# A change to a kernel

A Trainium2 kernel in raw Bass. Each change is traced through the code before it is run; then its result is given, and at the end why.

## The inputs

From the reference program:

~~~python
kernel_name = 'mk_metaformer_d2_conv_nhwc768_r4_f30307'
~~~

The reference program's inputs, by name, type and shape:

~~~text
x: float32 [4, 32, 32, 192]
L0_conv_qkv_w: float32 [576, 192]
L0_conv_qkv_b: float32 [576]
L0_conv_proj_w: float32 [192, 192]
L0_conv_proj_b: float32 [192]
L0_conv_rel_pos_h: float32 [63, 16]
L0_conv_rel_pos_w: float32 [63, 16]
L0_ffn_gate_w: float32 [8, 192]
L0_ffn_gate_bank: float32 [8, 192, 384]
L0_ffn_up_bank: float32 [8, 192, 384]
L0_ffn_down_bank: float32 [8, 384, 192]
L1_conv_qkv_w: float32 [576, 192]
L1_conv_qkv_b: float32 [576]
L1_conv_proj_w: float32 [192, 192]
L1_conv_proj_b: float32 [192]
L1_conv_rel_pos_h: float32 [63, 16]
L1_conv_rel_pos_w: float32 [63, 16]
L1_ffn_ln1_g: float32 [192]
L1_ffn_ln1_b: float32 [192]
L1_ffn_in_w: float32 [576, 192]
L1_ffn_in_b: float32 [576]
L1_ffn_out_w: float32 [192, 192]
L1_ffn_out_b: float32 [192]
L1_ffn_mlp_w1: float32 [192, 768]
L1_ffn_mlp_b1: float32 [768]
L1_ffn_mlp_w2: float32 [768, 192]
L1_ffn_mlp_b2: float32 [192]
L1_ffn_ln2_g: float32 [192]
L1_ffn_ln2_b: float32 [192]
L1_ffn_gate_w: float32 [4, 192]
L1_ffn_gate_b: float32 [4]
L1_ffn_exp_w1: float32 [4, 192, 768]
L1_ffn_exp_b1: float32 [4, 768]
L1_ffn_exp_w2: float32 [4, 768, 192]
L1_ffn_exp_b2: float32 [4, 192]
~~~

## The kernel

This version passes the check below. Parts that the changes do not touch are left out, as marked.

~~~python
from contextlib import ExitStack
import numpy as np
import concourse.bass as bass
from concourse import mybir
F32 = mybir.dt.float32
F16 = mybir.dt.float16
U32 = mybir.dt.uint32
ALU = mybir.AluOpType
ACT = mybir.ActivationFunctionType
AX = mybir.AxisListType
B, SIDE, C, NH, HD = 4, 32, 192, 12, 16
L = SIDE * SIDE
T = B * L
P = 128
TILES = T // P
CHUNK = 512
C0, C1 = P, C - P
GROUPS = 3
GH = NH // GROUPS
GW = GH * HD
KT = L // P
QSIDE = SIDE // 2
Q = QSIDE * QSIDE
PAIRS = B * NH // 2
RING = 3
HALF, HALVES = C // 2, 2 * B
R_REL = 0
R_QK = 64
R_MAX = 96
R_LOW = 97
R_END = R_LOW + HD
QUARTERS = 4
def ts(i, n):
    return bass.ts(i, n)
class Pool:
# ... lines 36 to 64 left out
    def sb(self, name, width, dt=F32, parts=P):
        return self.stack.enter_context(self.nc.sbuf_tensor(f"{self.name}_{name}", [parts, width], dt))
    def ps(self, name, width=CHUNK):
        return self.stack.enter_context(self.nc.psum_tensor(f"{self.name}_{name}", [P, width], F32))
    def sem(self, name):
        s = self.stack.enter_context(self.nc.semaphore(f"{self.name}_{name}"))
        self.sems.append(s)
        return s
# ... lines 73 to 79 left out
def layer_norm(nc, name, src, eps, stats, turned_to, ident, gain=None, shift=None, parts=None):
    with Pool(nc, name) as m:
# ... lines 82 to 89 left out
        with nc.Block() as block:
            @block.vector
            def _(dve):
# ... lines 93 to 119 left out
                if parts is not None:
                    xa_hi, xa_lo, xb = parts
# ... lines 122 to 131 left out
            def _(act):
                act.wait_ge(s_chain, VAR)
                act.activation(std[:, :], var[:, :], ACT.Sqrt).then_inc(s_std, 1)
                with act.Fori(0, TILES // 8) as it:
                    for u in range(2):
                        act.wait_ge(s_turned, it * 2 + (u + 3))
                        cols = ts(it * 2 + u, CHUNK)
                        for k, (tile, n) in enumerate(((t0[u], C0), (t1[u], C1))):
# ... lines 140 to 143 left out
                            if parts is not None:
                                act.activation(parts[2 * k][0:n, cols], tile[0:n, :], ACT.Identity,
                                               bias=bias, scale=scale).then_inc(s_hi, 1)
                        act.wait_ge(s_f32, it * 4 + (2 * u + 2))
                        if parts is not None:
# ... lines 149 to 162 left out
def front(nc, name, src, eps, stats, parts, ident, vt, w, scratch, kept, by_x=None, spare=None, load=None, back=None, hidden=None):
    rel = "rel_h" in w
    xa_hi, xa_lo, xb = parts
# ... lines 166 to 171 left out
    past = kept["past"]
    kept["past"] += 1
    with Pool(nc, name) as m:
# ... lines 175 to 187 left out
        raw_c, ch, cl = m.sb("rawc", W, parts=64), m.sb("ch", W, F16, parts=64), m.sb("cl", W, F16, parts=64)
        ones = m.sb("ones", CHUNK, F16, parts=64)
# ... lines 190 to 207 left out
        s_rel, s_rhi, s_rlo = m.sem("rel"), m.sem("rhi"), m.sem("rlo")
        if rel:
            raw = [m.sb(f"raw{k}", 2 * SIDE - 1, parts=GW) for k in range(2)]
            tab = [m.sb(f"tab{k}", REACH, parts=GW) for k in range(2)]
            th = [m.sb(f"th{k}", REACH, F16) for k in range(2)]
            tl = [m.sb(f"tl{k}", REACH, F16) for k in range(2)]
            own = m.sb("own", GH, parts=GW)
        vt4 = vt[:, :].rearrange("p (a k f) -> p a k f", a=PAIRS, k=KT)
# ... lines 216 to 221 left out
        def values_to(t):
            return vt4[:, NH // 2 * (t // KT):NH // 2 * (t // KT + 1), t % KT, :]
# ... lines 224 to 229 left out
        def store_qk(queue, b, g, s, done):
            for part, buf in enumerate((high, low)):
                queue.dma_start(scratch["qk"][s, heads_of(b, g), part, :, :],
                                buf[s * GW:(s + 1) * GW, g * T + b * L:g * T + (b + 1) * L]).then_inc(done, 16)
        def store_rel(queue, g, k, b, half, part, bufs):
            rows = scratch["rel"][k, heads_of(b, g), half, part]
            queue.dma_start(rows.rearrange("h r n -> r h n"),
                            bufs[k][g][C1 * half:C1 * (half + 1), b * L:(b + 1) * L]
                            ).then_inc(kept["rel"][k][g], 16)
        with nc.Block() as block:
            @block.sync
            def _(sp):
                if load:
                    for b in range(B):
                        sp.dma_start(src[:, b * KT * C:(b + 1) * KT * C].rearrange("p (t f) -> p t f", t=KT),
                                     load["x"][b * L:(b + 1) * L, :].rearrange("(t p) f -> p t f", p=P)
# ... lines 246 to 250 left out
                for half in range(2):
                    rows = slice(C1 * half, C1 * (half + 1))
                    sp.dma_start(raw_b[rows, 0:2 * C], w["wqk"][C0:C, :]).then_inc(s_w, 16)
                    sp.dma_start(raw_b[rows, 2 * C:W], w["wv"][C0:C, :]).then_inc(s_w, 16)
# ... lines 255 to 540 left out
            def _(act):
# ... lines 542 to 616 left out
                for g in range(GROUPS):
                    for k in range(2):
# ... lines 619 to 621 left out
                        if g == 2:
                            act.wait_ge(kept["qk"][k], 256 * (past + 1))
# ... lines 624 to 652 left out
def attention(nc, name, vt, rel, scratch, hot, ident16, by_pool, res, wo, bo, stats=None, room=None, spots=None, spare=None,
              ctx=None, kept=None):
    with Pool(nc, name) as m:
        versions = QUARTERS if rel else 1
        xh = ctx[0] if ctx else m.sb("x0", HALVES * L, F16, parts=HALF)[:, :]
        ka = [m.sb(f"ka{u}", 2 * L, F16) for u in range(2)]
        xl = ctx[1] if ctx else m.sb("x1", HALVES * L, F16, parts=HALF)[:, :]
        turns = kept["past"]
        def projected(queue):
            for part in kept["qk"]:
                queue.wait_ge(part, 256 * turns if rel else 256 * (turns - 1) + 128)
            if not rel:
                queue.wait_ge(kept["keys"], 2 * 16 * B * GROUPS)
                return
            for part in kept["rel"]:
                queue.wait_ge(part[0], 256 * turns)
        LOW = P // 2
        CHUNK_ROWS = ((0, 0), (1, LOW))
        qa = room or [m.sb(f"qa{u}", 2 * L, F16) for u in range(RING)]
        ka += [m.sb(f"ka{u}", 2 * L, F16) for u in range(2, RING)]
        halves = 2 if rel else 1
        RANK = 64 if rel else 3 * HD
        qm = [m.sb(f"qm{u}", halves * L, F16) for u in range(RING)]
        km = [m.sb(f"km{u}", L, F16) for u in range(RING)]
        vs = [m.sb(f"vs{u}", 2 * KT * 32) for u in range(RING)]
        osb = [m.sb(f"o{u}", CHUNK) for u in range(RING)]
        pr = [[m.sb(f"p{h}{k}", L) for k in range(2)] for h in range(2)]
        mx = m.sb("mx", 2 * KT * 2)
        m16, turned = m.sb("m16", 32, F16), m.sb("turned", 32, F16)
        mrow = [m.sb(f"mrow{u}", P, F16, parts=2 * KT) for u in range(RING)]
        z, rz = m.sb("z", 64, parts=HALF), m.sb("rz", 64, parts=HALF)
        num, inv = ([spare[0:HALF, k * L:(k + 1) * L] for k in range(2)] if spare is not None else
                    [m.sb(f"t{k}", L, parts=HALF)[:, :] for k in range(2)])
        pw = m.sb("pw", 2 * C, parts=HALF)
        pwh, pwl = (m.sb(n, 2 * C, F16, parts=HALF) for n in ("pwh", "pwl"))
        bias = m.sb("bias", C)
        s_rz = m.sem("rz")
        by_sync = {k: m.sem(f"{k}sync") for k in ("z", "rzst", "numinv")}
        past = by_pool["past"]
        by_pool["past"] += HALVES - 1
        s_mul, s_xh, s_x = m.sem("mul"), m.sem("xh"), m.sem("x")
        s_mul7, s_xh7, s_x7 = ([m.sem(f"{n}{c}") for c in range(2)] for n in ("mullast", "xhlast", "xlast"))
        s_pw, s_pwh, s_pwl, s_bias = m.sem("pw"), m.sem("pwh"), m.sem("pwl"), m.sem("bias")
        s_y, s_add, s_bn = m.sem("y"), m.sem("add"), m.sem("bn")
        heads = scratch["o"].rearrange("a (h c r) n -> (a h) c r n", h=2, c=2)
        zheads = scratch["rz"].rearrange("(h c) n -> h (c n)", c=2)
        sps = [m.ps(f"s{h}", L) for h in range(2)]
        mps = [m.ps(f"m{k}") for k in range(3)]
        ops = m.ps("o")
        wide = mps + [t[:, c * CHUNK:(c + 1) * CHUNK] for t in sps for c in range(2)]
        s_ones, s_flag = m.sem("ones"), m.sem("flag")
        s_ld = [m.sem(f"ld{u}") for u in range(RING)]
        s_lm = [m.sem(f"lm{u}") for u in range(RING)]
# ... lines 706 to 713 stand in the diff
        MAXES = 2 * 2 * KT
        ONES = RING if rel else 3 * RING
        def queries(h, version, first, count):
            at = (h * versions + version) * L + first
            return slice(at, at + count)
        def place(it, u, j):
            return it * (NH // 2) + (u - (B * NH // 2 - RING) * j)
        def load(sp, pair, u):
            heads = bass.ds(pair * 2, 2)
            for base in (R_QK,) if rel else (0, LOW):
                for part, row in ((0, base), (1, base + HD), (0, base + R_LOW - R_QK)):
                    sp.dma_start(ka[u][row:row + HD, :].rearrange("p (h n) -> p h n", h=2),
                                 scratch["qk"][1, heads, part, :, :].rearrange("h r n -> r h n")).then_inc(s_ld[u], 16)
            if not rel:
                for c, base in CHUNK_ROWS:
                    cols = slice(c * CHUNK, (c + 1) * CHUNK)
                    for part, row in ((0, base), (0, base + HD), (1, base + R_LOW - R_QK)):
                        sp.dma_start(qa[u][row:row + HD, :].rearrange("p (h n) -> p h n", h=2)[:, :, cols],
                                     scratch["qk"][0, heads, part, :, cols].rearrange("h r n -> r h n")
                                     ).then_inc(s_ld[u], 16)
                return
            for h in range(2):
                head = bass.ds(pair * 2 + h, 1)
                to = qa[u][:, h * versions * L:(h + 1) * versions * L]
                for part, row in ((0, R_QK), (0, R_QK + HD), (1, R_LOW)):
                    src = scratch["qk"][0, head, part, :, :].rearrange("a r n -> (a r) n").unsqueeze(1)
                    sp.dma_start(to[row:row + HD, :].rearrange("p (v n) -> p v n", v=versions),
                                 src.broadcast_to([HD, versions, L])).then_inc(s_ld[u], 16)
                for k in range(2):
                    for half in range(2):
                        row = R_REL + 2 * QSIDE * k
                        src = scratch["rel"][k, head, half].rearrange("a p r n -> (a p r) n").unsqueeze(1)
                        dst = to[row:row + 2 * QSIDE, :].rearrange("p (u s n) -> p u s n", u=2, s=2)
                        dst = dst[:, half, :, :] if k == 0 else dst[:, :, half, :]
                        sp.dma_start(dst, src.broadcast_to([2 * QSIDE, 2, L])).then_inc(s_ld[u], 16)
        def load_maxima(sp, pair, u):
            for h in range(2):
                head = bass.ds(pair * 2 + h, 1)
                base = 64 * h
                sp.dma_start(km[u][base:base + HD, :],
                             scratch["qk"][1, head, 0, :, :].rearrange("a r n -> (a r) n")).then_inc(s_lm[u], 16)
                src = scratch["qk"][0, head, 0, :, :].rearrange("a r n -> (a r) n").unsqueeze(1)
                sp.dma_start(qm[u][base:base + HD, :].rearrange("p (v n) -> p v n", v=halves),
                             src.broadcast_to([HD, halves, L])).then_inc(s_lm[u], 16)
                if not rel:
                    continue
                src = scratch["rel"][0, head, :, 0].rearrange("a v r n -> (a r) v n")
                sp.dma_start(qm[u][base + HD:base + 2 * HD, :].rearrange("p (v n) -> p v n", v=halves),
                             src).then_inc(s_lm[u], 16)
                for half in range(2):
                    row = base + (2 + half) * HD
# ... lines 765 to 783 stand in the diff
        items, PLAN = [(1, n) for n in range(EARLY, MAXES)] + [(2, n) for n in range(EARLY)], []
        for step in range(1, KT + 1):
            PLAN.append([[items.pop(0) for _ in range(2)] for _ in range(2)])
        assert not items
        USES = [item for steps in PLAN for step in steps for item in step]
        START = [(0, n) for n in range(MAXES)] + [(1, n) for n in range(EARLY)]
        def start_bank(pos):
            return pos % 3 if pos >= len(START) - 3 else pos % 7
        def free(item, pair):
            return s_mx, (pair + item[0]) * MAXES + (item[1] + 1)
        def use_bank(pe, pair, pos, item, u, skip=()):
            started = pair is None
            g = pos if started else len(START) + len(USES) * u + pos
            banks = (pos, pos + 1) if item[1] % 2 == 0 else ()
            if started:
                for b in banks:
                    for before in [p for p in range(b) if start_bank(p) == start_bank(b)][-1:]:
                        pe.wait_ge(*free(START[before], 0))
            else:
                for before in (b - 3 for b in banks):
                    while before >= 0 and USES[before][0] in skip:
                        before -= 3
                    pe.wait_ge(*free(USES[before], pair if before >= 0 else pair - 1))
            bank = wide[start_bank(pos)] if started else mps[g % 3]
            v = (u + item[0]) % RING
            n = item[1]
            h, qi, c = n % 2, n // 4, n // 2 % 2
            rows = slice(64 * h, 64 * h + RANK)
            q0 = (c if rel else 0) * L + qi * P
            ins = pe.matmul(bank[:, :], qm[v][rows, q0:q0 + P], km[v][rows, c * CHUNK:(c + 1) * CHUNK],
                            start=True, stop=True)
# ... lines 815 to 826 stand in the diff
                ins = pe.matmul(sps[h][:, c * CHUNK:(c + 1) * CHUNK], ka[u][rows, kcol],
                                qa[u][rows, queries(h, version, c * CHUNK, CHUNK)], start=True, stop=True)
            ins.then_inc(s_s, 1)
        def weigh(pe, pair, u, kt):
            pe.wait_ge(s_e, pair * 16 + (2 * kt + 2))
            if kt == 0:
                pe.wait_ge(s_vs, pair * 2 + 2)
                pe.wait_ge(s_o, pair + 1)
            for h in range(2):
                for c in range(2):
                    row = 32 * (2 * h + c)
                    ins = pe.matmul(ops[row:row + 32, :], vs[u][:, (h * KT + kt) * 32:(h * KT + kt + 1) * 32],
                                    pr[h][kt % 2][:, c * CHUNK:(c + 1) * CHUNK], start=kt == 0, stop=kt == KT - 1)
            ins.then_inc(s_pv, 1)
        def pe_pair(pe, turn, pair, u, skip=()):
            pos = 0
            def maxima(steps):
                nonlocal pos
                for item in steps:
                    if item[0] not in skip:
                        if item == (2, 0):
# ... lines 848 to 850 left out
            for step in range(1, KT + 1):
                if step < KT:
# ... lines 853 to 863 left out
        def dve_max(dve, pair, n, bank):
# ... lines 865 to 869 left out
            dve.tensor_reduce(m16[:, 0:2 * KT].rearrange("p (h q) -> p h q", h=2),
                              mx[:, :].rearrange("p (q c h) -> p h q c", c=2, h=2),
                              AX.X, ALU.max, negate=True).then_inc(s_m16, 1)
        def turn_maxima(dve, pair):
            dve.wait_ge(s_m16, pair + 2)
            dve.wait_ge(s_qm, 4 * pair)
            dve.transpose(turned[:, :], m16[:, :]).then_inc(s_row, 1)
        def act_row(act, pair, u, block):
            act.wait_ge(s_row, pair + 1)
            act.activation(mrow[u][:, block * 32:(block + 1) * 32], turned[block * 32:block * 32 + 2 * KT, :],
                           ACT.Copy).then_inc(s_qm, 1)
        def dve_pair(dve, pair, u, skip=()):
# ... lines 882 to 887 left out
        def stage_values(pool, pair, u):
            src = vt[:, ts(pair, KT * 2 * HD)].rearrange("p (k f) -> p k f", k=KT)
            for h in range(2):
                dst = vs[u][:, h * KT * 32:(h + 1) * KT * 32].rearrange("p (k f) -> p k f", k=KT)
# ... lines 892 to 894 left out
        def load_sums(queue, i, s):
            queue.dma_start(z[:, :], sums_of(i)).then_inc(s["z"], 16)
            for c in range(2):
                queue.dma_start(num[:, c * CHUNK:(c + 1) * CHUNK], heads[bass.ds(i * (2 * RING), 2 * RING), c, 0:HD, :]
                                ).then_inc(s["numinv"], 16)
        def load_inverses(queue, i, done, s, stored):
            queue.wait_ge(s_rz, done)
            queue.dma_start(scratch["rz"][bass.ds(i * (4 * RING), 4 * RING), :].rearrange("r (q n) -> r q n", n=64),
                            rz[:, :]).then_inc(s["rzst"], 16)
            queue.wait_ge(s["rzst"], stored * 16)
            queue.dma_start(inv, zheads[bass.ds(i * (2 * RING), 2 * RING), :].unsqueeze(1).broadcast_to(
                [2 * RING, HD, L])).then_inc(s["numinv"], 16)
# ... lines 907 to 909 left out
        def project(pe):
            pe.wait_ge(s_pwl, 1)
            pe.wait_ge(s_e, PAIRS * 16)
            for i in range(TILES // 2):
                b = i // (KT // 2)
                if i % (KT // 2) == 0 and b < B - 1:
                    pe.wait_ge(s_x, B + b + 1)
                elif b == B - 1 and i % 2 == 0:
                    pe.wait_ge(s_x, HALVES - 1)
                    pe.wait_ge(s_x7[i % (KT // 2) // 2], 1)
# ... lines 920 to 922 left out
                for t in range(2 * i, 2 * i + 2):
                    out = bank[:, t % 2 * C:(t % 2 + 1) * C]
                    for j in range(2):
                        at = slice((j * B + b) * L + t % KT * P, (j * B + b) * L + (t % KT + 1) * P)
# ... lines 927 to 946 left out
        def scale_last(engine, c):
            cols = slice(c * CHUNK, (c + 1) * CHUNK)
            engine.wait_ge(by_sync["numinv"], 48)
            engine.tensor_tensor(num[:, cols], num[:, cols], inv[:, cols], ALU.mult).then_inc(s_mul7[c], 1)
        def low_last(engine, c):
            cols, at = slice(c * CHUNK, (c + 1) * CHUNK), slice((HALVES - 1) * L + c * CHUNK,
                                                                (HALVES - 1) * L + (c + 1) * CHUNK)
            engine.wait_ge(s_xh7[c], 1)
            engine.tensor_tensor(xl[:, at], num[:, cols], xh[:, at], ALU.subtract).then_inc(s_x7[c], 1)
        yp = [sps[k // 2][:, k % 2 * CHUNK:(k % 2 + 1) * CHUNK] for k in range(4)]
        LAST = PAIRS // RING - 1
        LATE = [()] * (RING - 2) + [(2,), (1, 2)]
        with nc.Block() as block:
            @block.sync
            def _(sp):
                def first_maxima(u):
                    for h in range(2 if rel else 0):
                        sp.dma_start(km[u][64 * h + HD:64 * h + 64, :], spots).then_inc(s_lm[u], 16)
                    if not rel:
                        sp.wait_ge(s_ones, 3 * (u + 1))
                    load_maxima(sp, place(0, u, 0), u)
                def first_load(u):
                    for h in range(2 if rel else 0):
# ... lines 970 to 976 stand in the diff
                    sp.wait_ge(s_s, it * (16 * RING) + 16 * (u + 1 - RING))
                    load(sp, place(it, u, j), u)
                def stored(g):
                    if rel:
                        for part in kept["rel"]:
                            sp.wait_ge(part[g], 256 * turns)
                projected(sp)
                first_maxima(0)
# ... lines 985 to 997 stand in the diff
                for u in range(RING):
                    refill(B - 1, u, False, True)
                with sp.Fori(B, LAST) as it:
                    for u in range(RING):
# ... lines 1002 to 1008 stand in the diff
                load_sums(sp, HALVES - 1, by_sync)
                load_inverses(sp, HALVES - 1, HALVES, by_sync, 1)
            @block.gpsimd
            def _(pool):
                projected(pool)
                for u in range(RING):
                    stage_values(pool, u, u)
                pool.wait_ge(s_pw, 3 * 16)
                for n in range(TILES // 4):
# ... lines 1018 to 1031 stand in the diff
                    for part in kept["rel"] if rel else ():
                        pool.wait_ge(part[GROUPS - 1], 256 * turns)
                    pool.tensor_copy(xh[:, ts(it - 1, L)], num).then_inc(s_xh, 1)
                    pool.wait_ge(s_xh, it)
                    pool.tensor_tensor(xl[:, ts(it - 1, L)], num, xh[:, ts(it - 1, L)], ALU.subtract).then_inc(s_x, 1)
                    pool.wait_ge(s_x, it)
                with pool.Fori(1, B) as it:
# ... lines 1039 to 1044 stand in the diff
            def _(pe):
                pe.wait_ge(s_ones, ONES)
                pe.wait_ge(s_lm[0], 16 * MAX_LOADS + CONST)
                for pos, item in enumerate(START):
                    if item == (1, 0):
                        pe.wait_ge(s_lm[1], 16 * MAX_LOADS + CONST)
                    use_bank(pe, None, pos, item, 0)
                pe.wait_ge(s_mx, MAXES + EARLY - 3)
                pe.wait_ge(s_ld[0], 16 * LOADS + CONST)
                pe.wait_ge(s_flag, 16 * RING * (1 if rel else 2))
                score(pe, 0, 0, 0, 0, first=True)
                score(pe, 0, 0, 1, 0, first=True)
                with pe.Fori(0, LAST) as it:
                    for u in range(RING):
                        pe_pair(pe, it, it * RING + u, u)
                for u in range(RING):
                    pe_pair(pe, LAST, LAST * RING + u, u, LATE[u])
                project(pe)
            @block.vector
            def _(dve):
                projected(dve)
                for u in range(RING):
# ... lines 1067 to 1073 left out
                dve.sem_inc(s_o, 1)
                dve.memset(m16[:, :], 0.0).then_inc(s_m16, 1)
                dve.wait_ge(s_m16, 1)
                for pos, item in enumerate(START):
                    dve_max(dve, item[0], item[1], wide[start_bank(pos)])
                    if item == (0, MAXES - 1):
                        turn_maxima(dve, 0)
                for u in range(RING):
                    dve_pair(dve, u, u)
                    if u == 0:
                        dve.wait_ge(s_pwh, 1)
                        dve.scalar_tensor_tensor(out=pwl[:, :], in0=pw[:, :], scalar=W_SCALE, in1=pwh[:, :],
                                                 op0=ALU.mult, op1=ALU.subtract).then_inc(s_pwl, 1)
                with dve.Fori(1, LAST) as it:
                    for u in range(RING):
                        if u == 1:
                            invert(dve, by_pool, it + past)
                        dve_pair(dve, it * RING + u, u)
                for u in range(RING):
                    if u == 1:
                        invert(dve, by_pool, LAST + past)
                    dve_pair(dve, LAST * RING + u, u, LATE[u])
                for i in range(TILES // 2):
                    if i == 4:
                        invert(dve, by_sync, 1)
                    if i == 8:
                        scale_last(dve, 0)
                        low_last(dve, 0)
                    add(dve, i)
                moments(dve, TILES // 2 - 1)
                dve.wait_ge(s_add, TILES // 2)
            @block.scalar
            def _(act):
                def exp(pair, kt, h):
                    act.wait_ge(s_s, pair * 16 + (2 * kt + h + 1))
                    if kt >= 2:
                        act.wait_ge(s_pv, pair * KT + (kt - 1))
                    act.activation(pr[h][kt % 2][:, :], sps[h][:, :], ACT.Exp).then_inc(s_e, 1)
                def sums(turn, pair, u):
                    act.wait_ge(s_pv, pair * KT + KT)
                    act.wait_ge(s_st[u], (turn + 1) * 16)
                    act.activation(osb[u][:, :], ops[:, :], ACT.Copy).then_inc(s_o, 1)
                def store(pair, u):
                    act.wait_ge(s_o, pair + 2)
                    act.dma_start(scratch["o"][bass.ds(pair, 1)].rearrange("a p n -> (a p) n"),
                                  osb[u][:, :]).then_inc(s_st[u], 16)
                def act_pair(turn, pair, u, first=False, last=False):
                    for kt in range(KT):
                        for h in range(2):
                            exp(pair, kt, h)
                            if kt == ROWS + 1 and not last:
                                for block in (2 * h, 2 * h + 1):
                                    act_row(act, pair + 1, (u + 1) % RING, block)
                        if kt == 0 and not first:
                            sums(turn - (u == 0), pair - 1, (u - 1) % RING)
                        if kt == 1 and not first:
                            store(pair - 1, (u - 1) % RING)
                projected(act)
                for u in range(RING):
                    for row in (R_MAX,) if rel else (R_MAX, R_MAX - R_QK):
                        act.dma_start(ka[u][row:row + 1, :], scratch["one"]).then_inc(s_flag, 16)
                for j in range(2):
                    act.dma_start(pw[:, j * C:(j + 1) * C], wo[j * HALF:(j + 1) * HALF, :]).then_inc(s_pw, 16)
                act.dma_start(bias[:, :], bo.broadcast_to([P, C])).then_inc(s_pw, 16)
                act.wait_ge(s_pw, 3 * 16)
                act.activation(pwh[:, :], pw[:, :], ACT.Identity, scale=W_SCALE).then_inc(s_pwh, 1)
                for block in range(4):
                    act_row(act, 0, 0, block)
                for u in range(RING):
                    act_pair(0, u, u, first=u == 0)
                with act.Fori(1, LAST) as it:
                    for u in range(RING):
                        act_pair(it, it * RING + u, u)
                for u in range(RING):
                    act_pair(LAST, LAST * RING + u, u, last=u == RING - 1)
                sums(LAST, PAIRS - 1, RING - 1)
                store(PAIRS - 1, RING - 1)
                for c in range(2):
                    act.wait_ge(s_mul7[c], 1)
                    act.activation(xh[:, (HALVES - 1) * L + c * CHUNK:(HALVES - 1) * L + (c + 1) * CHUNK],
                                   num[:, c * CHUNK:(c + 1) * CHUNK], ACT.Copy).then_inc(s_xh7[c], 1)
def row_sums(scratch):
    return scratch["o"].rearrange("a (s r) n -> (a s) r n", r=32)[:, HD, :]
E8 = 8
class Gates:
    def __init__(self, m, xt, w, experts, iota, bias=None, b2=None):
        self.xt, self.w, self.experts, self.bias, self.b2 = xt, w, experts, bias, b2
        self.iota = iota.unsqueeze(1).broadcast_to([P, 4, E8])
        self.gw = [m.sb("gw0", 32), m.sb("gw1", 32, parts=C1)]
        self.gb = m.sb("gb", experts) if bias is not None else None
        self.b2s = m.sb("b2", experts * C) if b2 is not None else None
        self.logits, self.value, self.comb, self.scaled = (
# ... lines 1166 to 1294 left out
def feed_forward(nc, name, parts, room, res, blocks, mt, w_up, w_down, ident, gate_bank=None, b_up=None, gate=None,
# ... lines 1296 to 1304 left out
    xa_hi, xa_lo, xb = parts
    assert per_turn * blocks * mt % ring == 0
    with Pool(nc, name) as m:
# ... lines 1308 to 1333 left out
        LAST_BLOCK = (-1, blocks - 1)
        LAST_UNIT = (-1, blocks - 1, mt - 1)
# ... lines 1336 to 1338 left out
        with nc.Block() as block:
# ... lines 1340 to 1376 left out
            def _(pe):
# ... lines 1378 to 1406 left out
                def one_turn(it, first):
                    last = None if first else LAST_BLOCK
                    for c in range(per_turn):
                        for blk in range(blocks):
                            rise(it, c, blk, first)
                            if last is not None:
                                fall(it, *last)
                            last = (c, blk)
# ... lines 1415 to 1423 left out
            def _(act):
# ... lines 1425 to 1441 left out
                def one_turn(it, first):
                    last = None if first else LAST_UNIT
                    for c in range(per_turn):
                        for blk in range(blocks):
# ... lines 1446 to 1450 left out
                            for k in range(mt):
# ... lines 1452 to 1454 left out
                                if gated:
# ... lines 1456 to 1458 left out
                                    if last is not None:
                                        high_part(it, *last)
                                    last = (c, blk, k)
# ... lines 1462 to 1481 left out
            def _(dve):
# ... lines 1483 to 1525 left out
                def one_turn(it, first):
                    last, late = (None, None) if first else (LAST_BLOCK, LAST_UNIT)
                    for c in range(per_turn):
                        steps = gates.steps(dve, it * per_turn + c, res) if gates else []
                        for blk in range(blocks):
# ... lines 1531 to 1550 left out
                            if last is not None:
                                collect(it, *last)
                            while steps and blk == (1 if gated else 0):
                                steps.pop(0)()
                            last = (c, blk)
# ... lines 1556 to 1574 left out
def routed_experts(nc, name, res, rows, room, wide, stats, eps, ident, a, scratch, sent, back, experts, mt, w_gate,
                   gate_bank, w_up, w_down):
    bw, hid = mt * P, experts * mt * P
    BLOCKS = 2 * T // SPAN + experts - 1
# ... lines 1579 to 1587 left out
    with Pool(nc, name) as m:
# ... lines 1589 to 1594 left out
        gw = [m.sb("gw0", experts), m.sb("gw1", experts, parts=C1)]
# ... lines 1596 to 1607 left out
        past = m.sb("past", BLOCKS * experts)
# ... lines 1609 to 1614 left out
        by_pick = rows[:, :].bitcast(F16)[:, 0:PAIR * SLOTS]
# ... lines 1616 to 1620 left out
        done = [rows[:, at + u * 2 * C:at + (u + 1) * 2 * C] for u in range(AHEAD)]
# ... lines 1622 to 1648 left out
        with nc.Block() as block:
            @block.sync
            def _(sp):
# ... lines 1652 to 1668 left out
                for n in range(T // CHUNK):
                    sp.wait_ge(s_norm, 4 * n + 4)
                    sp.dma_start(xn[n * CHUNK:(n + 1) * CHUNK, :].rearrange("(t p) f -> p t f", p=P),
                                 rows[:, n * 4 * C:(n + 1) * 4 * C].rearrange("p (t f) -> p t f", t=4)).then_inc(s_xn, 16)
# ... lines 1673 to 1707 left out
            def _(pe):
# ... lines 1709 to 1717 left out
                for n in range(T // CHUNK):
# ... lines 1719 to 1721 left out
                    for j in range(4):
                        t = 4 * n + j
                        pe.transpose(t0[n % 2][:, j * P:(j + 1) * P], rows[:, t * C:t * C + C0], ident)
                        ins = pe.transpose(t1[n % 2][0:C1, j * P:(j + 1) * P], rows[:, t * C + C0:(t + 1) * C], ident)
# ... lines 1726 to 1865 left out
            def _(dve):
# ... lines 1867 to 1882 left out
                for t in range(TILES):
                    dve.tensor_scalar(rows[:, t * C:(t + 1) * C], res[:, t * C:(t + 1) * C], mean[:, t:t + 1],
# ... lines 1885 to 1954 left out
                link(dve.tensor_tensor(past[:, :].rearrange("p (b e) -> p b e", e=experts),
# ... lines 1956 to 1958 left out
                link(dve.tensor_reduce(owner[:, :], past[:, :].rearrange("p (b e) -> p b e", e=experts), AX.X, ALU.add))
# ... lines 1960 to 1996 left out
def turn(nc, name, src, parts, ident):
    xa_hi, xa_lo, xb = parts
# ... lines 1999 to 2024 left out
                    dve.wait_ge(s_hi, 2 * n + 2)
                    dve.tensor_tensor(xa_lo[:, cols], t0[n % 2][:, :], xa_hi[:, cols], ALU.subtract).then_inc(s_lo, 1)
                    dve.tensor_tensor(xb[C1:P, cols], t1[n % 2][0:C1, :], xb[0:C1, cols],
                                      ALU.subtract).then_inc(s_lo, 1)
def build(nc, a, out, stop=99):
    with ExitStack() as ctx:
        def sb(name, width, dt=F32, parts=P):
            return ctx.enter_context(nc.sbuf_tensor(name, [parts, width], dt))
        x = sb("x", TILES * C)
        y = sb("y", TILES * C)
        vt = sb("vt", TILES * C)
        xt = [sb("xt0", T), sb("xt1", T)]
        ident, ident16 = sb("ident", P), sb("ident16", P, F16)
        iota, cols = sb("iota", 8), sb("cols", 8)
        stats = sb("stats", TILES * 6)
        scratch = {
            "one": a["one"],
            "qk": nc.dram_tensor("qk_parts", [2, B * NH, 2, HD, L], F16, kind="Internal").ap(),
            "rel": nc.dram_tensor("rel_parts", [2, B * NH, 2, 2, QSIDE, L], F16, kind="Internal").ap(),
            "o": nc.dram_tensor("o_sums", [B * NH // 2, P, CHUNK], F32, kind="Internal").ap(),
            "xn": nc.dram_tensor("normed_rows", [T, C], F32, kind="Internal").ap(),
# ... lines 2046 to 2052 stand in the diff
                "keys": ctx.enter_context(nc.semaphore("keys_stored")),
                "const": ctx.enter_context(nc.semaphore("const_by_pool")),
                "rel": [[ctx.enter_context(nc.semaphore(f"rel{k}{g}_stored")) for g in range(GROUPS)] for k in range(2)]}
        idn = ident[:, :]
        def thirds(tile):
            wide = tile[:, :].bitcast(F16)
            return [wide[:, T * k:T * (k + 1)] for k in range(3)]
        parts = thirds(vt)
        hidden = [t[:, :].bitcast(F16) for t in xt]
        room = [t[:, 0:T].bitcast(F16) for t in (xt[0], xt[1], y)]
        stages = []
        first = {"x": a["x"], "ident": a["ident"], "a": a, "ident16": ident16[:, :], "iota": iota[:, :], "cols": cols}
        def conv(l, load=None, back=None):
            w = {k: a[f"{l}_{k}"] for k in ("wqk", "wv", "bias", "rel_h", "rel_w")}
            w["own"] = a["own"]
            halves = [t[:, k * T:(k + 1) * T] for t in hidden for k in range(2)]
            stages.append(lambda: front(nc, l + "qkv", x, 1e-6, stats, halves[0:3], idn, vt, w, scratch, kept,
                                        by_x=thirds(y), spare=hidden, load=load, back=back))
            stages.append(lambda: attention(nc, l + "att", vt, True, scratch, a["hot"], ident16[:, :], by_pool, x, a[f"{l}_wo"],
                                            a[f"{l}_bo"], stats, room, a["spots"], spare=y[:, T:T + 2 * L], kept=kept))
        conv("c0", load=first)
# ... lines 2074 to 2077 left out
        def hidden_qkv():
            with nc.sbuf_tensor("f1_parts", [P, TILES * C], F32) as wide:
# ... lines 2080 to 2082 left out
        stages.append(lambda: attention(nc, "f1att", vt, False, scratch, None, ident16[:, :], by_pool, y, a["f1_wo"], a["f1_bo"],
                                        ctx=[t[0:HALF, :] for t in hidden], kept=kept))
        stages.append(lambda: turn(nc, "f1turn", y, parts, idn))
        stages.append(lambda: feed_forward(nc, "mlp", parts, hidden, y, 1, 6, a["mlp_w1"], a["mlp_w2"], idn, b_up=a["mlp_b1"], b_down=a["mlp_b2"], stats=stats))
        stages.append(lambda: layer_norm(nc, "xm", y, 1e-5, stats, xt, idn, gain=cols[:, 4:6], shift=cols[:, 6:8],
                                         parts=parts))
        stages.append(lambda: feed_forward(nc, "moe", parts, hidden, y, 4, 6, a["exp_w1"], a["exp_w2"], idn, b_up=a["exp_b1"],
# ... lines 2090 to 2106 left out
def host_arrays(inputs):
# ... lines 2108 to 2132 left out
    a["one"] = np.ones((1, 2 * L), dtype=np.float16)
# ... lines 2134 to 2139 left out
    token = np.arange(L)
    row, column = (np.equal.outer(np.arange(QSIDE), t) for t in (token % Q // QSIDE, token % QSIDE))
    a["hot"] = np.concatenate([row, row, column, column]).astype(np.float16)
    wide = np.equal.outer(np.arange(SIDE), token % Q % QSIDE + token // Q % 2 * QSIDE)
    a["spots"] = np.concatenate([row, wide]).astype(np.float16)
# ... lines 2145 to 2157 left out
~~~

## The check

Each version is built for the chip and then run in the instruction-level simulator with its race detector on. The run must end, and the outputs must be finite and agree with the reference within bounds. A version can fail by a data race, a semaphore race, a deadlock, NaN or inf, wrong values, a read of memory that it has not written, or a refusal by the build. The simulator fills memory that was never written with NaN and refuses most reads of bytes that still belong to an earlier tile.

## Change 1, to the kernel above

~~~diff
--- before.py
+++ after.py
@@ -706,8 +706,12 @@
         s_vs, s_mm, s_mx = m.sem("vs"), m.sem("maxprod"), m.sem("maxima")
         s_m16, s_row, s_qm = m.sem("m16"), m.sem("maxrow"), m.sem("qamax")
         s_s, s_e, s_pv = m.sem("scores"), m.sem("exp"), m.sem("pv")
-        s_o, s_at = m.sem("out"), [m.sem(f"maxplaced{k}") for k in range(2)]
+        s_o, s_at = m.sem("out"), by_pool["placed"]
+        placed = tuple(by_pool["rows"])
+        by_pool["rows"][0] += PAIRS * (32 if rel else 64)
+        by_pool["rows"][1] += PAIRS * (32 * (versions - 1) if rel else 0)
         s_st = [m.sem(f"st{u}") for u in range(RING)]
+        went = m.sb("went", 1, parts=1)
         LOADS = 3 + 2 * 7 if rel else 12
         CONST = 2 * 16 if rel else 0
         MAX_LOADS = 2 * (5 if rel else 2)
@@ -765,19 +769,20 @@
                     src = scratch["rel"][1, head, half, 0].rearrange("a r n -> (a r) n").unsqueeze(1)
                     sp.dma_start(qm[u][row:row + QSIDE, :].rearrange("p (v n) -> p v n", v=halves),
                                  src.broadcast_to([QSIDE, halves, L])).then_inc(s_lm[u], 16)
-        def place_rows(sp, pair, u):
-            sp.wait_ge(s_qm, 4 * (pair + 1))
+        def place_rows(pool, pair, u):
+            pool.wait_ge(s_qm, 4 * (pair + 1))
+            pool.engine_nop()
             if not rel:
                 for c, base in CHUNK_ROWS:
                     row = base + R_MAX - R_QK
                     for h in range(2):
                         tiles = slice(h * KT + c * KT // 2, h * KT + (c + 1) * KT // 2)
-                        sp.dma_start(qa[u][row:row + 1, queries(h, 0, c * CHUNK, CHUNK)],
+                        pool.dma_start(qa[u][row:row + 1, queries(h, 0, c * CHUNK, CHUNK)],
                                      mrow[u][tiles, :]).then_inc(s_at[0], 16)
                 return
             for v in range(versions):
                 for h in range(2):
-                    sp.dma_start(qa[u][R_MAX:R_MAX + 1, queries(h, v, 0, L)],
+                    pool.dma_start(qa[u][R_MAX:R_MAX + 1, queries(h, v, 0, L)],
                                  mrow[u][h * KT:(h + 1) * KT, :]).then_inc(s_at[v > 0], 16)
         EARLY = 26
         ROWS = 2
@@ -815,12 +820,12 @@
             ins.then_inc(s_mm, 1)
         def score(pe, pair, u, h, kt, first=False):
             if kt == 0:
-                pe.wait_ge(s_at[0], (pair + 1) * (32 if rel else 64))
+                pe.wait_ge(s_at[0], (pair + 1) * (32 if rel else 64) + placed[0])
             if not first:
                 pe.wait_ge(s_e, pair * 16 + (2 * kt + h - 1))
             version = kt * P // Q if rel else 0
             if rel and kt == Q // P:
-                pe.wait_ge(s_at[1], (pair + 1) * (32 * (versions - 1)))
+                pe.wait_ge(s_at[1], (pair + 1) * (32 * (versions - 1)) + placed[1])
             kcol = slice(h * L + kt * P, h * L + (kt + 1) * P)
             for c, base in CHUNK_ROWS:
                 rows = slice(0, R_END) if rel else slice(base, base + R_END - R_QK)
@@ -970,7 +975,6 @@
                         sp.dma_start(ka[u][R_REL:R_QK, h * L:(h + 1) * L], hot).then_inc(s_ld[u], 16)
                     load(sp, place(0, u, 0), u)
                 def refill(it, u, j, after, last=False):
-                    place_rows(sp, it * RING + (u - 1), (u - 1) % RING)
                     if not last:
                         end = u == RING - 1
                         load_maxima(sp, place(it + end, (u + 1) % RING, after if end else j), (u + 1) % RING)
@@ -985,13 +989,11 @@
                 stored(1)
                 first_load(0)
                 first_maxima(1)
-                place_rows(sp, 0, 0)
                 first_load(1)
                 first_maxima(2)
                 first_load(2)
                 stored(2)
                 load_maxima(sp, place(1, 0, 0), 0)
-                place_rows(sp, 1, 1)
                 with sp.Fori(1, B - 1) as it:
                     for u in range(RING):
                         refill(it, u, False, False)
@@ -1002,7 +1004,6 @@
                         refill(it, u, True, True)
                 for u in range(RING):
                     refill(LAST, u, True, True, u == RING - 1)
-                place_rows(sp, PAIRS - 1, RING - 1)
                 sp.wait_ge(s_x, HALVES - 1)
                 for u in range(RING):
                     sp.wait_ge(s_st[u], 16 * (PAIRS // RING + 1))
@@ -1018,14 +1019,19 @@
                     tiles = res[:, 4 * n * C:4 * (n + 1) * C].rearrange("p (t f) -> p t f", t=4)
                     pool.tensor_tensor(tiles, tiles, bias[:, :].unsqueeze(1).broadcast_to([P, 4, C]),
                                        ALU.add).then_inc(s_bias, 1)
+                place_rows(pool, 0, 0)
+                place_rows(pool, 1, 1)
                 def turn(it, j):
                     for u in range(RING):
                         pool.wait_ge(s_pv, it * (KT * RING) + KT * (u + 1 - RING))
                         stage_values(pool, place(it, u, j), u)
+                        if u < RING - 1:
+                            place_rows(pool, it * RING + (u - 1), (u - 1) % RING)
                     for u in range(RING):
                         pool.wait_ge(s_st[u], it * 16 + 16)
                     load_sums(pool, it - 1, by_pool)
                     load_inverses(pool, it - 1, it, by_pool, it + past)
+                    place_rows(pool, it * RING + 1, 1)
                     pool.wait_ge(by_pool["numinv"], it * 48 + past * 48)
                     pool.tensor_tensor(num, num, inv, ALU.mult).then_inc(s_mul, 1)
                     pool.wait_ge(s_mul, it)
@@ -1039,6 +1045,7 @@
                     turn(it, False)
                 with pool.Fori(B, PAIRS // RING) as it:
                     turn(it, True)
+                place_rows(pool, PAIRS - 1, RING - 1)
                 scale_last(pool, 1)
                 low_last(pool, 1)
             @block.tensor
@@ -2046,7 +2053,7 @@
             "yd": nc.dram_tensor("expert_rows", [(2 * T // SPAN + 7) * SPAN, C], F32, kind="Internal").ap(),
             "rz": nc.dram_tensor("rz_rows", [2 * B * NH, CHUNK], F32, kind="Internal").ap(),
         }
-        by_pool = {"past": 0} | {k: ctx.enter_context(nc.semaphore(f"{k}_by_pool")) for k in ("z", "rzst", "numinv")}
+        by_pool = {"past": 0, "rows": [0, 0], "placed": [ctx.enter_context(nc.semaphore(f"row{k}_by_pool")) for k in range(2)]} | {k: ctx.enter_context(nc.semaphore(f"{k}_by_pool")) for k in ("z", "rzst", "numinv")}
         sent = {k: [ctx.enter_context(nc.semaphore(f"{k}{r}_by_pool")) for r in range(n)] for k, n in (("fetch", 3), ("back", T // CHUNK))}
         back = {"top": sb("top", 2 * TILES), "give": sb("give", 2 * TILES, U32), "sems": sent["back"]}
         kept = {"past": 0, "qk": [ctx.enter_context(nc.semaphore(f"qk{g}_stored")) for g in range(GROUPS)],
~~~

### Trace

1. Hunks in order.
- `s_at` becomes `by_pool["placed"]`, two semaphores that live across stages. `placed` snapshots `by_pool["rows"]`, which then grows by the stage's total.
- New tile `went`, [1, 1] fp32, with no use in the diff.
- `place_rows` is issued on gpsimd and gains `pool.engine_nop()`. It reads `mrow[u]`, writes the maximum row of `qa[u]`, waits on `s_qm` and increments `s_at`.
- `score` adds `placed[0]` and `placed[1]` to its `s_at` waits.
- Four `place_rows` calls leave the sync block, and with them its waits on `s_qm`.
- The gpsimd block gains calls for pairs 0 and 1, two in the `u` loop, one after `load_inverses` and one after the loops.
- `by_pool` gains `rows` and `placed`.

2. Counts on `s_at`. PAIRS = 24. With rel, a pair gives 2 × 16 = 32 on `s_at[0]` and 3 × 2 × 16 = 96 on `s_at[1]`. Without rel it gives 4 × 16 = 64 on `s_at[0]`. Stage totals are 768 and 2304 with rel, 1536 and 0 without, which match the additions to `rows`. `placed` is taken before the additions, so the first stage waits from 0 and the next from (768, 2304). The offsets agree with the increments.

3. Coverage of pairs on gpsimd. The prologue places 0 and 1. `turn(it)` places 3it−1 in slot 2 (u = 0), 3it in slot 0 (u = 1) and 3it+1 in slot 1. For it = 1 that is 2, 3, 4; for it = 4 it is 11, 12, 13; for it = 7 it is 20, 21, 22; the tail places 23 in slot 2. Each pair is placed once, ascending, in slot pair % 3.

4. Legality. `mrow` and `qa` are both F16, so there is no cast. The Trainium skill, "DMA: Bandwidth & Descriptors", allows plain DMAs from GpSimd as SWDGE, with all 16 engines posting +1, so each DMA still gives 16. The code shown does not define `engine_nop`. `went` is neither written nor read and adds 4 bytes.

5. Can gpsimd's new waits close a cycle? Turn 1, by hand.
- u = 0 waits `s_pv` ≥ 8 − 0: 24 + 8 × (−2) = 8, so pair 0 is weighed. It then places pair 2, needing `s_qm` ≥ 12. `act_row` for pair 2 runs in `act_pair` of pair 1 at kt = 3, which needs scores of pair 1, placed in the prologue, and `vs[1]`, staged in the prologue.
- u = 1 waits `s_pv` ≥ 16 and stages slot 1. It places pair 3 with `s_qm` ≥ 16, raised during pair 2, which is already placed.
- u = 2 waits `s_pv` ≥ 24 (pair 2 weighed). `s_st[u]` ≥ 32 needs `store` of pair 2, issued at kt = 1 of `act_pair` 3, and pair 3 is placed.
- `load_inverses` waits `s_rz` ≥ 1, from `invert` before `dve_pair(4)`, after `dve_pair(3)`. By `USES`, pair 3 carries maxima of pairs 4 and 5, issued inside `pe_pair(3)`. The body of `pe_pair` is left out; it calls `score` for the next pair at its end, since the prologue scores pair 0 at kt = 0. The maxima come in steps 1 to 8, and a wait for pair 4's row placed ahead of step 8's maxima would block `dve_pair(3)`, then `invert`, then gpsimd, which places pair 4 only after `load_inverses`.

6. Following that chain. `PLAN` has KT = 8 steps of two groups of two items: 6 items (1, 26..31), then 26 items (2, 0..25), 32 in all. The last four, (2, 22..25), belong to step 8. The printed lines are `for step in range(1, KT + 1): if step < KT:`. Steps 1 to 7 therefore hold the scores of kt = step for the current pair, and step 8 is where kt = 0 of the next pair can stand, given that the prologue issues `score(pe, 0, 0, h, 0, first=True)` outside `pe_pair`. Two groups per step match two heads per step, which suggests one group per `score`. With any step-8 group after `score(pair + 1, h, 0)`, the chain is:
- `score` of pair 4 at kt = 0 waits `s_at[0]` ≥ 5 × 32 = 160;
- that needs `place_rows(pool, 4, 1)`, which follows `queue.wait_ge(s_rz, done)` in `load_inverses`;
- `s_rz` needs `invert`, which follows `dve_pair(dve, 3, 0)` on vector;
- `dve_pair(3)` needs the step-8 maxima of `pe_pair(3)`, behind the blocked `score`.
Lines 853 to 863, 882 to 887 and 907 to 909 decide the order and are left out. In the passing version sync placed pair 4 on `s_qm` ≥ 20 alone, so that version gives no evidence against this cycle. The dependence of pair 4's placement on `s_rz` is new.

7. Last turn. In `turn(7)`, pair 22 is placed after `s_rz` ≥ 7, which follows `dve_pair(21)` with `LATE[0] = ()`: the same chain as step 6. Pair 23 needs `s_qm` ≥ 96, raised in `act_pair` 22, with pair 22 placed by then.

8. Writes of the maximum row against earlier readers. Placing pair p overwrites the row of `qa[p % 3]` that scores of pair p−3 read. `s_qm` ≥ 4(p+1) follows exps of pair p−1, which wait on `s_s` past all scores of p−3. This closes it for p ≥ 3. Against `load` there is no overlap: with rel, `load` writes rows 0–63, 64–95 and 97–112, and R_MAX = 96; without rel, rows 0–31 and 33–48 (plus 64), and the maximum row is 32 or 96.

9. `mrow[u]` rewritten at pair p+3 follows scores of p+2, which wait for `s_at` counts that include pair p's DMAs. Ordered as before.

10. Waits lost from sync. `refill(it, u)` loses `s_qm` ≥ 4(3it + u) before `load_maxima` into slot (u+1) % 3. With q = 3it + u, the load is for pair q+1 and overwrites the `qm`, `km` of pair q−2. What remains ahead of it is the previous refill's `s_s` ≥ 16(q−3), all scores of pair q−4. Maxima of pair q−2 run as (2, 0..25) in `pe_pair(q−4)` and (1, 26..31) in `pe_pair(q−3)`, after those scores. The load is therefore unordered with matmuls that read the slot.

11. The earliest case. `load_maxima(sp, place(1, 0, 0), 0)` previously came after `place_rows(sp, 0, 0)`, whose `s_qm` ≥ 4 implied that all 32 maxima matmuls of pair 0 had finished. Now only `projected` and `stored(1)`, `stored(2)` stand before it, and these concern DRAM stores of `front`. It writes `km[0]` and `qm[0]` while `first_maxima(0)` may still be in flight on the same rows, and while `use_bank` reads them in `START`. Both loads increment `s_lm[0]`, so `pe.wait_ge(s_lm[0], 16 * MAX_LOADS + CONST)` = 192 can also be met by a mix of the first 12 DMAs and the next 10. The same skill page warns that completion is not FIFO per issuing engine and that DMAs sharing a semaphore fill each other's count.

12. Weighing. The cycle of step 6 rests on unseen lines and would come at pair 4. The fault of step 11 rests on printed lines, holds on every schedule and comes before pair 0 is scored. It shows either as the unordered second write of `km[0]` and `qm[0]` or as the ambiguous wait on `s_lm[0]`. The write lacks order with both the first load and the matmul reads as soon as it is issued, so a data race is forecast, with a semaphore race on `s_lm[0]` second.

Verdict before the run: it fails with a data race (chance of passing: 3 in 100).

### Result

The version failed with a data race.

~~~text
RaceCondition: Single-core race (core 0)
WRITE(c0att_km0) without proper synchronization with prior op READ(c0att_km0) which is PE instruction #909, but this WRITE is only synchronized with PE instructions through #880. The current op is SDMA packets on HWDGE queue of SP (qSPDynamicHW) engines 0,1,2,3,4,5,6,7,8,9,10,11,12,13,14,15 (#210 on engine 0).
Prior Instruction I-3471 :  PE Matmult wait:S[c0att_maxima]>=23 out=[dt.float32@c0att_m0_set:[[512, 128], [1, 512]]] in=[dt.float16@c0att_km0_set:[[1024, 64], [1, 512]], dt.float16@c0att_qm0_set+896:[[2048, 64], [1, 128]]] start_tensor_calc=True stop_tensor_calc=True tile_size=(64, 128) tile_position=(0, 0)  update:S[c0att_maxprod]++1
Current Instruction I-2163 :  SP DMACopy wait:S[rel12_stored]>=256 out=[dt.float16@c0att_km0_set:[[1024, 16], [1, 1024]]] in=[dt.float16@qk_parts_set+1966080:[[1024, 16], [1, 1024]]] queue=qSPDynamicHW mode=Copy oob_is_err=True cce_op=AluOpType.bypass single_packet=False ant_dge_precooked=True  update:S[c0att_lm0]+=16
~~~

## Trying a fix

Step 11 found this fault. The SP copy I-2163 into `c0att_km0`, waiting only on `rel12_stored` >= 256, is the load with `place(1, 0, 0)`; the PE matmul I-3471 (#909, beyond #880) is a pair 0 maximum. Step 10 names the same slip in `refill`.

~~~diff
--- before.py
+++ after.py
@@ -976,4 +976,5 @@
                     load(sp, place(0, u, 0), u)
                 def refill(it, u, j, after, last=False):
+                    sp.wait_ge(s_qm, 4 * (it * RING + u))
                     if not last:
                         end = u == RING - 1
@@ -990,4 +991,5 @@
                 first_load(0)
                 first_maxima(1)
+                sp.wait_ge(s_qm, 4)
                 first_load(1)
                 first_maxima(2)
@@ -1020,4 +1022,7 @@
                     pool.tensor_tensor(tiles, tiles, bias[:, :].unsqueeze(1).broadcast_to([P, 4, C]),
                                        ALU.add).then_inc(s_bias, 1)
+                for part in kept["rel"] if rel else ():
+                    for g in range(1, GROUPS):
+                        pool.wait_ge(part[g], 256 * turns)
                 place_rows(pool, 0, 0)
                 place_rows(pool, 1, 1)
@@ -1030,7 +1035,7 @@
                     for u in range(RING):
                         pool.wait_ge(s_st[u], it * 16 + 16)
+                    place_rows(pool, it * RING + 1, 1)
                     load_sums(pool, it - 1, by_pool)
                     load_inverses(pool, it - 1, it, by_pool, it + past)
-                    place_rows(pool, it * RING + 1, 1)
                     pool.wait_ge(by_pool["numinv"], it * 48 + past * 48)
                     pool.tensor_tensor(num, num, inv, ALU.mult).then_inc(s_mul, 1)
~~~

The `s_qm` waits put sync's loads behind the maxima again, with the old counts. Gpsimd now also waits for the group 1 and 2 stores, which sync had ahead of its rows; those of group 1 may still read memory under `qa`. Placing pair 3it+1 before `load_inverses` removes the likely cycle of step 6; its `s_qm` needs only exps of a placed pair. Left-out lines and the persistent counts remain the risk. Chance of passing: 77 in 100.

The patched version passed the check.

The pass confirms that the restored `s_qm` waits cure the race. It does not show that the gpsimd waits or the move were needed: both rest on left-out lines. "which sync had ahead of its rows" is false for group 2 at pair 0: `place_rows(sp, 0, 0)` stood before `stored(2)`. "needs only exps" omits pair 4's maxima, `turn_maxima` and `act_row`. The rows stay on gpsimd. A simulator pass settles nothing about the chip.

## Why change 1 failed

A write into `km[0]` must be ordered after the slot's earlier matmul reads; the message states the rule. Before the change, `place_rows(sp, 0, 0)` protected this load with `s_qm` ≥ 4, which follows pair 0's maxima (the link to `s_mm` is not printed).

A chip has the hazard too: the Trainium skill, "Trainium Architecture — The Big Picture", calls unsynced concurrent access to one memory real. The softmax division likely cancels a wrong shift unless `Exp` overflows or underflows (not run).

The trace in hindsight. Step 11 decided it: right load, right lost wait. The message names the matmul read, not the overlapping first load or the `s_lm[0]` count of 192.

Step 10 is likely false in part (the order inside `pe_pair` is left out): "after those scores". By `PLAN`, items (2, 0..17) fall in steps 2 to 6, likely ahead of pair q−4's kt = 7 scores. Items (1, 26..31) keep the finding valid (not run). Step 10 also does not fit the first `refill` (q = 3): no earlier `refill` and no `s_s` wait stand ahead of its `load_maxima`, and pair 1's first 26 maxima run in `START`.

Steps 5 to 7 guessed the order inside the left-out `pe_pair`. Their cycle through `s_rz` stays unsettled: the race came first, and the patched version places pair 3it+1 before `load_inverses`, so its pass does not show whether the old position would have hung. Step 11's link from `s_qm` ≥ 4 back to pair 0's matmuls also rests on left-out lines.

In the patched version the `s_qm` waits on sync also hold the second load behind pair 0's maxima, and so behind the wait on `s_lm[0]` that precedes them. That removes the mixed count.

To carry over. When a helper that opens with a wait moves from one queue to another in raw Bass, list every later DMA on the old queue that refills a ring slot. Check that a remaining wait still orders each one after the slot's last reader, starting with the first reuse in the prologue.
